# Group-1 LayerNorm statistics moved later in the attention prologue, on the scalar and Pool engines

A Trainium2 kernel in raw Bass, reviewed for correctness before it was run.

## The reference

~~~python
import numpy as np
import jax
import jax.numpy as jnp
def _softmax(x, axis=-1):
    return jax.nn.softmax(x, axis=axis)
def _gelu(x):
    return jax.nn.gelu(x, approximate=True)
def _silu(x):
    return jax.nn.silu(x)
def _sigmoid(x):
    return jax.nn.sigmoid(x)
def _layernorm(x, axis=-1, eps=1e-05):
    m = jnp.mean(x, axis=axis, keepdims=True)
    v = jnp.var(x, axis=axis, keepdims=True)
    return (x - m) / jnp.sqrt(v + eps)
def _scatter_add(tgt, idx, src, axis=0):
    return tgt.at[idx].add(src)
def _segment_sum(src, seg, n):
    return jax.ops.segment_sum(src, seg, n)
kernel_name = 'mk_flamingo_gated_d1_seqx_r4_15c073'
def setup_inputs(seed: int=0):
    np.random.seed(seed)
    _w = jnp.asarray
    def _rec_inputs():
        import jax
        import jax.numpy as jnp
        _rk = jax.random.key(seed)
        x = -0.0003929 + 0.9999 * jax.random.normal(jax.random.fold_in(_rk, 1), (4, 1024, 256), jnp.float32)
        _lenS = 1024 - jax.random.randint(jax.random.fold_in(_rk, 7), (4,), 0, max(1, 1024 // 4) + 1, jnp.int32)
        _lenS2 = 77 - jax.random.randint(jax.random.fold_in(_rk, 8), (4,), 0, max(1, 77 // 4) + 1, jnp.int32)
        _ctx_1024P = jax.random.normal(jax.random.fold_in(_rk, 11), (4, 16, 256), jnp.float32)
        _ctx_1024c = jax.random.dirichlet(jax.random.fold_in(_rk, 511), 0.3 * jnp.ones((16,), jnp.float32), (4, 77))
        _ctx_1024t = jnp.einsum('bsk,bkd->bsd', _ctx_1024c, _ctx_1024P)
        _ctx_1024t = _ctx_1024t * jax.lax.rsqrt(jnp.mean(jnp.square(_ctx_1024t)) + 1e-12) * 0.953939
        ctx_1024 = 2.81802e-05 + 1.00001 * (_ctx_1024t + 0.3 * jax.random.normal(jax.random.fold_in(_rk, 611), (4, 77, 256), jnp.float32))
        fside_1xSxS2_0 = 0.000675642 + 1.00031 * jax.random.normal(jax.random.fold_in(_rk, 12), (1, 1024, 77), jnp.float32)
        _g = jax.random.normal(jax.random.fold_in(_rk, 9001), (2, 1), jnp.float32)
        _g = jnp.sign(_g) * jnp.maximum(jnp.abs(_g), 1.0) + (_g == 0) * 1.0
        g_xattn = _g[0]
        g_ffn = _g[1]
        return (x, ctx_1024, fside_1xSxS2_0, g_xattn, g_ffn)
    x, ctx_1024, fside_1xSxS2_0, g_xattn, g_ffn = _rec_inputs()
    def _L0_xattn_setup():
        import jax, jax.numpy as jnp
        import numpy as np
        import math
        D = 256
        B, S = (8, 512)
        def _proj(x, W1, b1, W2, b2):
            h = jnp.einsum('bsd,od->bso', x, W1) + b1
            return jnp.einsum('bsd,od->bso', h, W2) + b2
        key = jax.random.key(seed)
        ks = jax.random.split(key, 8)
        q = jax.random.normal(ks[0], (B, S, D), dtype=jnp.float32)
        k = jax.random.normal(ks[1], (B, S, D), dtype=jnp.float32)
        v1 = jax.random.normal(ks[2], (B, S, D), dtype=jnp.float32)
        mask = jax.random.normal(ks[3], (1, S, S), dtype=jnp.float32)
        lim = 1.0 / math.sqrt(D)
        W1 = jax.random.uniform(ks[4], (D, D), jnp.float32, -lim, lim)
        b1 = jax.random.uniform(ks[5], (D,), jnp.float32, -lim, lim)
        W2 = jax.random.uniform(ks[6], (D, D), jnp.float32, -lim, lim)
        b2 = jax.random.uniform(ks[7], (D,), jnp.float32, -lim, lim)
        return {'q': q, 'k': k, 'v1': v1, 'mask': mask, 'W1': W1, 'b1': b1, 'W2': W2, 'b2': b2}
    _L0_xattn_all = _L0_xattn_setup()
    _L0_xattn_in = {k: v for k, v in _L0_xattn_all.items() if k in ('W1', 'b1', 'W2', 'b2')}
    del _L0_xattn_all
    def _L0_ffn_setup():
        import jax, jax.numpy as jnp
        import numpy as np
        B, S, DIM, FFN, E = (4, 512, 256, 1024, 8)
        key = jax.random.key(seed)
        k0, k1, k2, k3 = jax.random.split(key, 4)
        scale = 0.02
        return {'hidden_states': jax.random.normal(k0, (B, S, DIM), jnp.float32), 'router_w': jax.random.normal(k1, (DIM, E), jnp.float32) * scale, 'router_b': jnp.zeros((E,), jnp.float32), 'w1': jax.random.normal(k2, (E, DIM, 2 * FFN), jnp.float32) * scale, 'w2': jax.random.normal(k3, (E, FFN, DIM), jnp.float32) * scale}
    _L0_ffn_all = _L0_ffn_setup()
    _L0_ffn_in = {k: v for k, v in _L0_ffn_all.items() if k in ('router_w', 'router_b', 'w1', 'w2')}
    del _L0_ffn_all
    return {'x': x, 'ctx_1024': ctx_1024, 'fside_1xSxS2_0': fside_1xSxS2_0, 'g_xattn': g_xattn, 'g_ffn': g_ffn, 'L0_xattn_W1': _L0_xattn_in['W1'], 'L0_xattn_b1': _L0_xattn_in['b1'], 'L0_xattn_W2': _L0_xattn_in['W2'], 'L0_xattn_b2': _L0_xattn_in['b2'], 'L0_ffn_router_w': _L0_ffn_in['router_w'], 'L0_ffn_router_b': _L0_ffn_in['router_b'], 'L0_ffn_w1': _L0_ffn_in['w1'], 'L0_ffn_w2': _L0_ffn_in['w2']}
def reference(x, ctx_1024, fside_1xSxS2_0, g_xattn, g_ffn, L0_xattn_W1, L0_xattn_b1, L0_xattn_W2, L0_xattn_b2, L0_ffn_router_w, L0_ffn_router_b, L0_ffn_w1, L0_ffn_w2):
    import jax
    import jax.numpy as jnp
    def _L0_xattn_ref(q, k, v1, mask, W1, b1, W2, b2):
        import jax, jax.numpy as jnp
        import numpy as np
        import math
        D = 256
        B, S = (8, 512)
        def _proj(x, W1, b1, W2, b2):
            h = jnp.einsum('bsd,od->bso', x, W1) + b1
            return jnp.einsum('bsd,od->bso', h, W2) + b2
        qp = _proj(q, W1, b1, W2, b2)
        kp = _proj(k, W1, b1, W2, b2)
        scale = 1.0 / math.sqrt(qp.shape[-1])
        qk = jnp.einsum('bqd,bkd->bqk', qp, kp) * scale
        qk = qk + mask
        attn = jax.nn.softmax(qk, axis=-1)
        return jnp.einsum('bqk,bkd->bqd', attn, v1)
    def _L0_ffn_ref(hidden_states, router_w, router_b, w1, w2):
        import jax, jax.numpy as jnp
        import numpy as np
        B, S, DIM, FFN, E = (4, 512, 256, 1024, 8)
        b, s, d = hidden_states.shape
        x = hidden_states.reshape(-1, d)
        logits = x @ router_w + router_b
        route = jax.nn.softmax(logits, axis=1)
        max_prob = jnp.max(route, axis=1, keepdims=True)
        max_ind = jnp.argmax(route, axis=1)
        out = jnp.zeros_like(x)
        num_experts = w1.shape[0]
        for e in range(num_experts):
            h = x @ w1[e]
            a, g = jnp.split(h, 2, axis=1)
            y = jax.nn.silu(a) * g @ w2[e]
            out = jnp.where((max_ind == e)[:, None], y, out)
        out = out * max_prob
        return out.reshape(b, s, d)
    x = x + jnp.tanh(g_xattn[0]) * _L0_xattn_ref(_layernorm(x, axis=-1), ctx_1024, ctx_1024, fside_1xSxS2_0, L0_xattn_W1, L0_xattn_b1, L0_xattn_W2, L0_xattn_b2)
    x = x + jnp.tanh(g_ffn[0]) * _L0_ffn_ref(_layernorm(x, axis=-1), L0_ffn_router_w, L0_ffn_router_b, L0_ffn_w1, L0_ffn_w2)
    return x
_drawn_inputs = setup_inputs
def setup_inputs(seed=0):
    import zlib
    import numpy as np
    out = dict(_drawn_inputs(seed))
    spreads = {'L0_ffn_router_b': (0.0, 0.8)}
    factors = {'L0_xattn_b1': 8.0,
     'L0_xattn_W2': 3.224,
     'L0_xattn_b2': 8.0,
     'L0_ffn_router_w': 8.0,
     'L0_ffn_w1': 8.0,
     'L0_ffn_w2': 8.0}
    for name, (base, spread) in spreads.items():
        noise = np.random.default_rng([zlib.crc32(name.encode()), seed]).standard_normal(out[name].shape)
        drawn = base * np.exp(spread * noise) if base else spread * noise
        out[name] = jnp.asarray(drawn.astype(out[name].dtype))
    for name, factor in factors.items():
        out[name] = (out[name] * factor).astype(out[name].dtype)
    return out
~~~

## The kernel before

This version passed the check below.

Parts that the change does not touch are left out, as marked.

~~~python
from contextlib import ExitStack
import concourse.bass as bass
from concourse import mybir
FP32 = mybir.dt.float32
FP32R = mybir.dt.float32r
I32 = mybir.dt.int32
FP16 = mybir.dt.float16
ALU = mybir.AluOpType
ACT = mybir.ActivationFunctionType
AX = mybir.AxisListType
P = 128
def flamingo_block(nc, x, ctx_kv, mask, g_xattn, g_ffn, w1, b1, w2, b2, router_w, router_b, e_w1, e_w2, out):
    B, S, D = x.shape
    KEYS = ctx_kv.shape[1]
    E, _, F2 = e_w1.shape
    F = F2 // 2
    DC = D // P
    NG = S // P
    N = B * S
    NT = N // P
    KB = B * KEYS
    EPS = 1e-5
    SCALE = float(D) ** -0.5
    XW = D + E
    ROW = XW + 2
    KW = KEYS + E
    MIN_TILES = 3
    PIECES = 3
    PW = F2
    EW = PIECES * PW
    MAXT = NT + MIN_TILES * (E - 1)
    COLS = MAXT + 2
    HALF = 512
    HC = HALF // P
    HT = NT // 2
    FIRST = 3
    RES = 4
    RW = D + 1
# ... lines 39 to 43 left out
    rows = nc.dram_tensor("residual_rows", (N, ROW), FP32).ap()
# ... lines 45 to 48 left out
    with ExitStack() as top:
# ... lines 50 to 52 left out
        def sem(name):
            return top.enter_context(nc.semaphore(name))
# ... lines 55 to 66 left out
        x_stack = ExitStack()
        x_all = buffers(x_stack, nc.sbuf_tensor)("x_all", [P, NG, B, ROW])
        x_stack.close()
        slot_iota = sb1("slot_iota", [P, P, NT], FP16)
# ... lines 71 to 109 left out
        m_mean = sb0("m_mean", [P, 2, DC])
        x_seen = staging[:, DC * PW:DC * PW + B * D].rearrange("p (b d) -> p b d", b=B)
        x_sum = sb0("x_sum", [P, 2, B])
        x_square = sb0("x_square", [P, B])
        ctx_t = sb0("ctx_t", [P, DC, KB])
        m_t, m_c = (x_t[:, 1, k].rearrange("p (c d) -> p c d", c=DC) for k in range(2))
        b1_in = sb0("b1_in", [P, DC])
        b2_in = sb0("b2_in", [P, DC])
# ... lines 118 to 147 left out
        ps_s = [ps1(f"ps_s{k}", [P, 512]) for k in range(2)]
        ps_p = ps1("ps_p", [P, 512])
        ps_o = [ps1(f"ps_o{k}", [P, 512]) for k in range(3)]
        ps_l = ps_o[2]
# ... lines 152 to 193 left out
        mean_step = sem("mean_step")
        x_sum_step = sem("x_sum_step")
        m_psum = sem("m_psum")
        mc_psum = sem("mc_psum")
        mc_ready = sem("mc_ready")
# ... lines 199 to 207 left out
        vr_ready = sem("vr_ready")
        square_ready = sem("square_ready")
        bn1_ready = sem("bn1_ready")
        mv1_ready = sem("mv1_ready")
        pool_step = sem("pool_step")
        rstd1_ready = sem("rstd1_ready")
        mt_ready = sem("mt_ready")
        bias_ready = sem("bias_ready")
        tab_ready = sem("tab_ready")
# ... lines 217 to 230 left out
        x1_ready = sem("x1_ready")
        bn2_ready = sem("bn2_ready")
        mv2_ready = sem("mv2_ready")
        route_step = sem("route_step")
        route_pool = sem("route_pool")
        centered = sem("centered")
        gate_exp = sem("gate_exp")
        onehot_ready = sem("onehot_ready")
        ranks_psum = sem("ranks_psum")
        pos_ready = sem("pos_ready")
        gate_ready = sem("gate_ready")
        iotas_ready = sem("iotas_ready")
        hot_ready = sem("hot_ready")
        logits_ready = sem("logits_ready")
        gate_stored = sem("gate_stored")
        lists_step = sem("lists_step")
        lists_ready = sem("lists_ready")
        tables_ready = sem("tables_ready")
        w_hi_ready = sem("w_hi_ready")
        w_ready = sem("w_ready")
        idx_now_ready = sem("idx_now_ready")
        gathered = sem("gathered")
        res_ready = sem("res_ready")
        xnorm_ready = sem("xnorm_ready")
        xt_psum = sem("xt_psum")
        xhi_ready = sem("xhi_ready")
        xlo_ready = sem("xlo_ready")
        up_psum = [sem(f"up_psum{j}") for j in range(2)]
        silu_ready = [sem(f"silu_ready{j}") for j in range(2)]
        hidden_ready = [sem(f"hidden_ready{j}") for j in range(2)]
        ht_psum = [sem(f"ht_psum{j}") for j in range(2)]
        hhi_ready = [sem(f"hhi_ready{j}") for j in range(2)]
        hlo_ready = [sem(f"hlo_ready{j}") for j in range(2)]
        down_psum = [sem(f"down_psum{j}") for j in range(2)]
        out_ready = sem("out_ready")
        scattered = sem("scattered")
        W_CHUNK = PW // 2
        EARLY = 6
        QUARTERS = 4
        QW = PW // QUARTERS
        N_CHUNK = PIECES * PW // W_CHUNK
        block = top.enter_context(nc.Block())
        @block.sync
        def _(sp):
            sp.dma_start(w2_in[:], w2.rearrange("(c p) d -> p c d", p=P)).then_inc(w2_loaded, 16)
            sp.dma_start(ctx_in[:], ctx_kv.rearrange("b k d -> k b d")).then_inc(ctx_loaded, 16)
            sp.dma_start(w1_in[:], w1.rearrange("(c p) d -> p c d", p=P)).then_inc(w1_loaded, 16)
            for g in range(NG):
                sp.dma_start(x_all[:, g, :, 0:D], x_groups[g]).then_inc(x_loaded[g], 16)
            for k in range(PIECES):
                if k:
                    sp.wait_ge(piece_loaded, 16 * k)
                if k == DC:
                    sp.wait_ge(square_ready, 1)
                at = staging[:, k * PW:(k + 1) * PW]
                if k < DC:
                    sp.dma_start(at, e_w1_pieces[k]).then_inc(piece_loaded, 16)
                else:
                    sp.dma_start(at.rearrange("p (c n) -> p c n", n=D), e_w2_pieces[0]).then_inc(piece_loaded, 16)
            for g in range(NG):
                sp.wait_ge(rstd2_ready, g + 1)
                sp.dma_start(rows_groups[g], x_all[:, g]).then_inc(first_stored if g < FIRST else rows_stored, 16)
            sp.wait_ge(first_stored, 16 * FIRST)
            sp.wait_ge(rows_stored, 16 * (NG - FIRST))
            sp.wait_ge(gate_ready, 1)
            with nc.allow_non_contiguous_dma(reason="one gate per row"):
                for b in range(B):
                    sp.dma_start(rows_gate[b], gate[:].rearrange("p (s b o) -> p s b o", b=B, o=1)[:, :, b]).then_inc(gate_stored, 16)
            for p in range(PIECES, E * PIECES):
                e, k = divmod(p, PIECES)
                sp.wait_ge(w_ready, p + 1 - PIECES)
                sp.wait_ge(piece_loaded, 16 * p)
                at = staging[:, k * PW:(k + 1) * PW]
                if k < DC:
                    sp.dma_start(at, e_w1_pieces[e * DC + k]).then_inc(piece_loaded, 16)
                else:
                    sp.dma_start(at.rearrange("p (c n) -> p c n", n=D), e_w2_pieces[e]).then_inc(piece_loaded, 16)
        @block.gpsimd
        def _(pool):
            step = [0]
            def link(instruction):
                step[0] += 1
                instruction.then_inc(pool_step, 1)
                pool.wait_ge(pool_step, step[0])
            link(nc.gpsimd.memset(ident[:], 0.0))
            nc.gpsimd.affine_select(out=ident[:], in_=ident[:], compare_op=ALU.not_equal, fill=1.0, base=0,
                                    pattern=[[-1, P]], channel_multiplier=1).then_inc(consts_ready, 1)
            nc.gpsimd.memset(mean_of[:], 1.0 / D)
            nc.gpsimd.memset(minus_half[:], -0.5).then_inc(consts_ready, 1)
            nc.gpsimd.memset(restart[:], 1.0)
            link(nc.gpsimd.memset(not_before[:], 0.0))
            nc.gpsimd.memset(restart[:, :, 0], 0.0)
            nc.gpsimd.affine_select(out=not_before[:], in_=not_before[:], compare_op=ALU.is_gt, fill=-1.0, base=0,
                                    pattern=[[1, P]], channel_multiplier=-1)
            nc.gpsimd.memset(ones[:], 1.0)
            nc.gpsimd.iota(part_iota[:], [[0, 1]], base=0, channel_multiplier=1, allow_small_or_imprecise_dtypes=True)
            nc.gpsimd.iota(expert_m8[:], [[1, E]], base=-E, channel_multiplier=0, allow_small_or_imprecise_dtypes=True)
            token_of = token_v[:].rearrange("p (g b) -> p g b", b=B)
            for h in range(2):
                nc.gpsimd.iota(token_of[:, :, h * (B // 2):(h + 1) * (B // 2)], [[P, NG], [S, B // 2]],
                               base=h - (1 - h) * (N // 2), channel_multiplier=1,
                               allow_small_or_imprecise_dtypes=True).then_inc(consts_ready, 1)
            def norm1(first_group, end_group):
                n = (end_group - first_group) * B
                at = slice(first_group, end_group)
                if first_group == 1:
                    pool.wait_ge(square_ready, 1)
                    link(nc.gpsimd.tensor_scalar(var_eps1[:, 1], x_square[:], 1.0 / D, EPS, ALU.mult, ALU.add))
                else:
                    pool.wait_ge(mv1_ready, end_group if end_group == 1 else end_group - 1)
                    link(nc.gpsimd.tensor_scalar(var_eps1[:, at], mv1[:, at, :, 1], EPS, None, ALU.add))
                nc.gpsimd.tensor_tensor(out=rstd1[:, at], in0=var_eps1[:, at],
                                        in1=minus_half[:, 0:n].rearrange("p (g b) -> p g b", b=B),
                                        op=ALU.pow).then_inc(rstd1_ready, end_group - first_group)
            def mask1(g):
                if g == 0:
                    pool.wait_ge(mask_loaded, 16)
                    pool.wait_ge(bias_ready, 1)
                if g >= 2:
                    pool.wait_ge(masked_ready, g - 1)
                nc.gpsimd.tensor_tensor(out=mask_c[:, g % 2], in0=bias_c[:].rearrange("p (b k) -> p b k", b=B),
                                        in1=mask_in[:, g:g + 1, :].to_broadcast([P, B, KEYS]),
                                        op=ALU.add).then_inc(mask_c_ready, 1)
            def norm2(g):
                r = g % 2
                pool.wait_ge(mv2_ready, g + 1)
                link(nc.gpsimd.tensor_scalar(var_eps2[:, r], mv2[:, r, :, 1], EPS, None, ALU.add))
                link(nc.gpsimd.tensor_tensor(out=rstd2[:, g], in0=var_eps2[:, r], in1=minus_half[:, 0:B], op=ALU.pow))
                nc.gpsimd.tensor_copy(x_all[:, g, :, XW + 1], rstd2[:, g])
                nc.gpsimd.tensor_tensor(out=x_all[:, g, :, XW], in0=mv2[:, r, :, 0], in1=rstd2[:, g],
                                        op=ALU.mult).then_inc(rstd2_ready, 1)
                link(nc.gpsimd.tensor_tensor(out=logit_tmp[:], in0=x_all[:, g, :, D:XW],
                                             in1=rstd2[:, g].unsqueeze(2).to_broadcast([P, B, E]), op=ALU.mult))
                if g == 0:
                    pool.wait_ge(router_b_loaded, 16)
                nc.gpsimd.tensor_tensor(out=logits[:, g * B:(g + 1) * B], in0=logit_tmp[:],
                                        in1=router_b_all[:].unsqueeze(1).to_broadcast([P, B, E]),
                                        op=ALU.add).then_inc(logits_ready, 1)
            def low0(c):
                pool.wait_ge(w_hi_ready, c + 1)
                at = slice(c * W_CHUNK, (c + 1) * W_CHUNK)
                lo = nc.gpsimd.tensor_tensor(out=w_lo[:, at], in0=staging[:, at], in1=w_hi[:, at].bitcast(FP32),
                                             op=ALU.subtract)
                if c % 2:
                    lo.then_inc(w_ready, 1)
            for g in range(EARLY - 1):
                norm1(g, g + 1)
            mask1(0)
            mask1(1)
            norm1(EARLY - 1, EARLY)
            for i in range(NG + 2):
                if 2 <= i + 1 < NG:
                    mask1(i + 1)
                if i < NG - EARLY:
                    norm1(EARLY + i, EARLY + i + 1)
                if 0 <= i - 2 < NG:
                    norm2(i - 2)
                if 0 <= i - 1 < N_CHUNK:
                    low0(i - 1)
                if i == NG - 1:
                    pool.wait_ge(first_stored, 16 * FIRST)
                    nc.gpsimd.iota(slot_iota[:], [[1, P], [0, NT]], base=0, channel_multiplier=0,
                                   allow_small_or_imprecise_dtypes=True)
                    nc.gpsimd.iota(col_iota[:], [[1, COLS], [0, NT]], base=0, channel_multiplier=0,
                                   allow_small_or_imprecise_dtypes=True).then_inc(iotas_ready, 1)
            def gather_rows(t, index):
                pool.indirect_dma_start(x_sorted[:], None, rows, bass.IndirectOffsetOnAxis(ap=index, axis=0),
                                        bounds_check=last_row(t), oob_is_err=False).then_inc(gathered, 16)
            def last_row(t):
                return N - 1 if isinstance(t, int) else pool.snap((t >> 6) + (N - 1))
            pool.wait_ge(gate_stored, 16 * B)
            pool.wait_ge(lists_ready, 1)
            for t in range(3):
                if t:
                    pool.wait_ge(xnorm_ready, t)
                    pool.wait_ge(res_ready, t)
                gather_rows(t, idx_gather[:, t:t + 1])
            pool.wait_ge(lists_ready, 3)
            pool.wait_ge(tables_ready, 1)
            last_tile = pool.value_load(last_sorted[:, 0:1], min_val=E * MIN_TILES - 1, max_val=MAXT - 1)
            total = pool.snap(last_tile + 1)
            def index_copies(t):
                pool.wait_ge(gathered, t * 16 + 32)
                if not (isinstance(t, int) and t == 1):
                    pool.wait_ge(scattered, t * 16 - 16)
                nc.gpsimd.tensor_copy(idx_now[:, 0:1], idx_gather[:, bass.ds(t + 2, 1)]).then_inc(idx_now_ready, 1)
                nc.gpsimd.tensor_copy(idx_now[:, 1:2], idx_scatter[:, bass.ds(t - 1, 1)]).then_inc(idx_now_ready, 1)
                pool.wait_ge(idx_now_ready, t * 2)
            def scatter(t, tile_rows):
                limit = last_row(t)
                pool.wait_ge(out_ready, t + 2)
                pool.indirect_dma_start(out_rows, bass.IndirectOffsetOnAxis(ap=idx_now[:, 1:2], axis=0), tile_rows[:],
                                        None, bounds_check=limit, oob_is_err=False).then_inc(scattered, 16)
            def low_part(t):
                piece = pool.value_load(tile_piece[:, bass.ds(t, 1)], min_val=0, max_val=E * PIECES - 1)
                with pool.If(piece > 0):
                    src = pool.snap((piece % PIECES) * PW)
                    dst = pool.snap(((piece // PIECES) & 1) * EW + src)
                    pool.wait_ge(w_hi_ready, piece + (N_CHUNK - PIECES + 1))
                    for q in range(QUARTERS):
                        lo = nc.gpsimd.tensor_tensor(out=w_lo[:, bass.ds(dst + q * QW, QW)],
                                                     in0=staging[:, bass.ds(src + q * QW, QW)],
                                                     in1=w_hi[:, bass.ds(dst + q * QW, QW)].bitcast(FP32),
                                                     op=ALU.subtract)
                    lo.then_inc(w_ready, 1)
            def tile(t):
                index_copies(t)
                pool.wait_ge(xnorm_ready, t + 2)
                pool.wait_ge(res_ready, t + 2)
                gather_rows(t + 2, idx_now[:, 0:1])
                scatter(t - 1, out_tile)
                low_part(t)
            low_part(0)
            tile(1)
            with pool.Fori(2, total) as t:
                tile(t)
            pool.wait_ge(scattered, last_tile * 16)
            nc.gpsimd.tensor_copy(idx_now[:, 1:2], idx_scatter[:, bass.ds(last_tile, 1)]).then_inc(idx_now_ready, 1)
            pool.wait_ge(idx_now_ready, last_tile * 2 + 1)
            scatter(last_tile, out_last)
            pool.wait_ge(gathered, total * 16 + 32)
            pool.wait_ge(scattered, total * 16)
        @block.scalar
        def _(act):
            with nc.allow_non_contiguous_dma(reason="small vectors"):
                act.dma_start(b1_in[:], b1.rearrange("(c p) -> p c", p=P)).then_inc(b_loaded, 16)
                act.dma_start(b2_in[:], b2.rearrange("(c p) -> p c", p=P)).then_inc(b_loaded, 16)
            act.dma_start(router_in[:], router_w.rearrange("(c p) e -> p c e", p=P)).then_inc(router_loaded, 16)
            act.dma_start(gates_in[:, 0:1], g_xattn.partition_broadcast(P)).then_inc(gates_loaded, 16)
            act.dma_start(gates_in[:, 1:2], g_ffn.partition_broadcast(P)).then_inc(gates_loaded, 16)
            act.dma_start(mask_in[:], mask_groups).then_inc(mask_loaded, 16)
            act.dma_start(router_b_all[:], router_b.partition_broadcast(P)).then_inc(router_b_loaded, 16)
            act.wait_ge(ctxt_psum, 1)
            nc.scalar.copy(ctx_t[:, 0], ps_s[0][:, 0:KB]).then_inc(ctxt_ready[0], 1)
            act.wait_ge(gates_loaded, 32)
            nc.scalar.activation(tanh_g[:], gates_in[:], ACT.Tanh).then_inc(tanh_ready, 1)
            act.wait_ge(ctx_loaded, 16)
            act.wait_ge(tanh_ready, 1)
            nc.scalar.activation(values[:, :, 0:D], ctx_in[:], ACT.Copy, scale=tanh_g[0:KEYS, 0:1]).then_inc(values_ready, 1)
            act.wait_ge(x_loaded[1], 16)
            for b in range(B):
                last = nc.scalar.activation(x_seen[:, b], x_all[:, 1, b, 0:D], ACT.Copy, accum_out=x_sum[:, 0, b:b + 1])
            last.then_inc(x_sum_step, 1)
            act.wait_ge(m_psum, 1)
            nc.scalar.copy(m_t[:], ps_p[:].rearrange("p (c d) -> p c d", c=DC)).then_inc(mt_ready, 1)
            act.wait_ge(x_sum_step, 1)
            nc.scalar.mul(x_sum[:, 1], x_sum[:, 0], -1.0 / D).then_inc(x_sum_step, 1)
            act.wait_ge(x_sum_step, 2)
            for b in range(B):
                last = nc.scalar.activation(x_seen[:, b], x_all[:, 1, b, 0:D], ACT.Square, bias=x_sum[:, 1, b:b + 1],
                                            accum_out=x_square[:, b:b + 1])
            last.then_inc(square_ready, 1)
            def copy_xt(g):
                act.wait_ge(xt1_psum, g + 1)
                if g >= 2:
                    act.wait_ge(scores_psum, g - 1)
                for k in range(DC):
                    last = nc.scalar.copy(x_t[:, g % 2, k], ps_xt[k][:])
                last.then_inc(xt1_ready, 1)
            act.wait_ge(kp_psum, 1)
            act.wait_ge(bq_step, 1)
            nc.scalar.activation(kp_t[:, 0], ps_o[0][:, 0:KB], ACT.Identity, bias=bq[:, 0:1]).then_inc(kp_ready[0], 1)
            copy_xt(0)
            for dc in range(DC):
                act.wait_ge(keys_psum, dc + 1)
                nc.scalar.mul(keys_t[:, dc, :, 0:KEYS],
                              (ps_p, ps_o[1])[dc][:, 0:KB].rearrange("p (b k) -> p b k", b=B), SCALE).then_inc(keys_ready, 1)
            act.wait_ge(bias_psum, 1)
            nc.scalar.mul(bias_c[:], ps_s[1][:, 0:KB], SCALE).then_inc(bias_ready, 1)
            def high0(c):
                if c % 2 == 0:
                    act.wait_ge(piece_loaded, 16 * (c // 2 + 1))
                at = slice(c * W_CHUNK, (c + 1) * W_CHUNK)
                nc.scalar.copy(w_hi[:, at], staging[:, at]).then_inc(w_hi_ready, 1)
            def copy_pt(g):
                act.wait_ge(pt_psum, g + 1)
                if g >= 2:
                    act.wait_ge(attn_psum, B * (g - 1))
                nc.scalar.copy(probs_t[:, g % 2], ps_p[0:KEYS, :]).then_inc(pt_ready, 1)
            def softmax(g):
                r = g % 2
                act.wait_ge(max_ready, g + 1)
                if g >= 2:
                    act.wait_ge(pt_psum, g - 1)
                    act.wait_ge(inv_ready, g - 1)
                for b in range(B):
                    last = nc.scalar.activation(probs[:, r, b], masked[:, r, b], ACT.Exp, bias=neg_max[:, r, b:b + 1],
                                                accum_out=prob_sum[:, r, b:b + 1])
                last.then_inc(probs_ready, 1)
            for i in range(NG + 1):
                if i + 1 < NG:
                    copy_xt(i + 1)
                if 0 <= i - 1 < NG:
                    copy_pt(i - 1)
                if i < NG:
                    softmax(i)
                if i < N_CHUNK:
                    high0(i)
            act.wait_ge(centered, 1)
            nc.scalar.activation(work_e[:], work_b[:], ACT.Exp).then_inc(gate_exp, 1)
            act.wait_ge(tab_psum, 1)
            nc.scalar.copy(tables[:], ps_p[0:4, 0:P]).then_inc(tables_ready, 1)
            act.wait_ge(tables_ready, 1)
            last_tile = act.value_load(last_sorted[:, 0:1], min_val=E * MIN_TILES - 1, max_val=MAXT - 1)
            total = act.snap(last_tile + 1)
            def x_high(t):
                act.wait_ge(xt_psum, t + 1)
                nc.scalar.copy(xt_hi[:], px[:, 0:D].rearrange("p (k n) -> p k n", k=DC)).then_inc(xhi_ready, 1)
            def residual_copy(t):
                act.wait_ge(gathered, t * 16 + 16)
                act.wait_ge(gathered, t * 16 + 16)
                nc.scalar.copy(residual[:, bass.ds((t & (RES - 1)) * RW, RW)], x_sorted[:, 0:RW]).then_inc(res_ready, 1)
            def gate_half(t, j, start):
                act.wait_ge(up_psum[j], t + 1)
                if not start:
                    act.wait_ge(hidden_ready[j], t)
                nc.scalar.activation(silu[:, j], pa[j][:], ACT.Silu).then_inc(silu_ready[j], 1)
            def h_high(t, j, start):
                act.wait_ge(ht_psum[j], t + 1)
                if not start:
                    act.wait_ge(down_psum[j], t + j)
                nc.scalar.copy(ht_hi[:, j], ph[j][:]).then_inc(hhi_ready[j], 1)
            residual_copy(0)
            x_high(0)
            def tile(t, start):
                gate_half(t, 0, start)
                residual_copy(t + 1)
                act.wait_ge(up_psum[1], t + 1)
                x_high(t + 1)
                gate_half(t, 1, start)
                piece = act.value_load(tile_piece[:, bass.ds(t, 1)], min_val=0, max_val=E * PIECES - 1)
                first = act.value_load(tile_first[:, bass.ds(t, 1)], min_val=0, max_val=MAXT)
                h_high(t, 0, start)
                with act.If(piece > 0):
                    slot = ((piece // PIECES) & 1) * EW
                    src = (piece % PIECES) * PW
                    act.wait_ge(down_psum[1], first + 1)
                    act.wait_ge(piece_loaded, (piece + 1) * 16)
                    act.wait_ge(piece_loaded, (piece + 1) * 16)
                    nc.scalar.copy(w_hi[:, bass.ds(slot + src, PW)], staging[:, bass.ds(src, PW)]).then_inc(w_hi_ready, 1)
                h_high(t, 1, start)
            tile(0, True)
            with act.Fori(1, total) as t:
                tile(t, False)
        @block.vector
        def _(dve):
            def stats1(g):
                n = g + 1 if g < 1 else g
                dve.wait_ge(x_loaded[g], 16)
                for b in range(B):
                    last = nc.vector.bn_stats(bn1[:, g, b], x_all[:, g, b, 0:D])
                last.then_inc(bn1_ready, 1)
                dve.wait_ge(bn1_ready, n)
                for b in range(B):
                    last = nc.vector.bn_aggr(mv1[:, g, b], bn1[:, g, b])
                last.then_inc(mv1_ready, 1)
            dve.wait_ge(w2t_psum, 1)
            nc.vector.tensor_copy(w2_t[:], ps_o[0][:].rearrange("p (c d) -> p c d", c=DC)).then_inc(w2t_ready, 1)
            dve.wait_ge(ctxt_psum, 1)
            nc.vector.tensor_copy(ctx_t[:, 1], ps_s[1][:, 0:KB]).then_inc(ctxt_ready[1], 1)
            dve.wait_ge(router_mean_psum, 1)
            nc.vector.tensor_tensor(out=router_c[:], in0=router_in[:],
                                    in1=ps_xt[0][:, 0:E].unsqueeze(1).to_broadcast([P, DC, E]),
                                    op=ALU.subtract).then_inc(router_c_ready, 1)
            dve.wait_ge(router_c_ready, 1)
            nc.vector.tensor_copy(keys_t[:, :, :, KEYS:KW],
                                  router_c[:].unsqueeze(2).to_broadcast([P, DC, B, E])).then_inc(keys_ready, 1)
            stats1(0)
            dve.wait_ge(bq_psum, 1)
            nc.vector.tensor_tensor(out=bq[:], in0=ps_l[:, E:E + DC], in1=b2_in[:], op=ALU.add).then_inc(bq_step, 1)
            dve.wait_ge(bq_step, 1)
            nc.vector.tensor_copy(bq_wide[:], bq[:].unsqueeze(2).to_broadcast([P, DC, P])).then_inc(bq_step, 1)
            dve.wait_ge(mc_psum, 1)
            m_wide = ps_o[1][:].rearrange("p (c d) -> p c d", c=DC)
            nc.vector.tensor_reduce(m_mean[:, 0], m_wide, AX.X, ALU.add).then_inc(mean_step, 1)
            dve.wait_ge(mean_step, 1)
            nc.vector.tensor_scalar(m_mean[:, 1], m_mean[:, 0], 1.0 / D, None, ALU.mult).then_inc(mean_step, 1)
            dve.wait_ge(mean_step, 2)
            nc.vector.tensor_tensor(out=m_c[:], in0=m_wide, in1=m_mean[:, 1].unsqueeze(2).to_broadcast([P, DC, D]),
                                    op=ALU.subtract).then_inc(mc_ready, 1)
            dve.wait_ge(kp_psum, 1)
            nc.vector.tensor_scalar(kp_t[:, 1], ps_s[0][:, 0:KB], bq[:, 1:2], None, ALU.add).then_inc(kp_ready[1], 1)
            stats1(2)
            stats1(3)
            stats1(4)
            stats1(5)
            def router_values():
                dve.wait_ge(vr_psum, 1)
                nc.vector.tensor_scalar(values[:, :, D:XW], ps_l[0:KEYS, 16:16 + B * E].rearrange("p (b e) -> p b e", b=B),
                                        tanh_g[0:KEYS, 0:1], None, ALU.mult).then_inc(vr_ready, 1)
            def mask_and_max(g):
                r = g % 2
                scored = ps_s[r][:, 0:B * KW].rearrange("p (b k) -> p b k", b=B)
                dve.wait_ge(scores_psum, g + 1)
                dve.wait_ge(mask_c_ready, g + 1)
                if g >= 2:
                    dve.wait_ge(probs_ready, g - 1)
                dve.wait_ge(rstd1_ready, g + 1)
                for b in range(B):
                    last = nc.vector.scalar_tensor_tensor(out=masked[:, r, b], in0=scored[:, b, 0:KEYS],
                                                          scalar=rstd1[:, g, b:b + 1], in1=mask_c[:, r, b],
                                                          op0=ALU.mult, op1=ALU.add)
                last.then_inc(masked_ready, 1)
                nc.vector.tensor_copy(x_all[:, g, :, D:XW], scored[:, :, KEYS:KW]).then_inc(x_logits_ready, 1)
                dve.wait_ge(masked_ready, g + 1)
                nc.vector.tensor_reduce(neg_max[:, r], masked[:, r], AX.X, ALU.max, negate=True).then_inc(max_ready, 1)
            def invert_sums(g):
                r = g % 2
                dve.wait_ge(probs_ready, g + 1)
                nc.vector.reciprocal(prob_inv[:, r], prob_sum[:, r]).then_inc(inv_ready, 1)
                dve.wait_ge(inv_ready, g + 1)
            def add_attention(g):
                r = g % 2
                dve.wait_ge(x_logits_ready, g + 1)
                for b in range(B):
                    dve.wait_ge(attn_psum, B * g + b + 1)
                    nc.vector.scalar_tensor_tensor(out=x_all[:, g, b, 0:XW], in0=ps_o[(B * g + b) % 3][:, 0:XW],
                                                   scalar=prob_inv[:, r, b:b + 1], in1=x_all[:, g, b, 0:XW],
                                                   op0=ALU.mult, op1=ALU.add).then_inc(x1_ready, 1)
            def stats2(g):
                r = g % 2
                dve.wait_ge(x1_ready, B * (g + 1))
                for b in range(B):
                    last = nc.vector.bn_stats(bn2[:, r, b], x_all[:, g, b, 0:D])
                last.then_inc(bn2_ready, 1)
                dve.wait_ge(bn2_ready, g + 1)
# ... lines 657 to 661 left out
            for i in range(NG + 2):
# ... lines 663 to 668 left out
                if i == 0:
                    router_values()
                if i < NG - EARLY:
                    stats1(EARLY + i)
            step = [0]
            def link(instruction):
# ... lines 675 to 802 left out
        def _(pe):
            mm = nc.tensor.matmul
            def transpose_tokens(g):
# ... lines 806 to 808 left out
                for k in range(DC):
                    for b in range(B):
                        last = nc.tensor.transpose(ps_xt[k][:, b * P:(b + 1) * P], x_all[:, g, b, k * P:(k + 1) * P],
                                                   ident[:])
                last.then_inc(xt1_psum, 1)
# ... lines 814 to 833 left out
            for dc in range(DC):
                for k in range(DC):
                    last = mm(ps_p[:, dc * D:(dc + 1) * D], w1_in[:, k, dc * P:(dc + 1) * P], w2_t[:, k], start=k == 0,
                              stop=k == DC - 1)
            last.then_inc(m_psum, 1)
            pe.wait_ge(b_loaded, 32)
            for oc in range(DC):
# ... lines 841 to 843 left out
            last.then_inc(bq_psum, 1)
            pe.wait_ge(mt_ready, 1)
            for oc in range(DC):
                for dc in range(DC):
                    last = nc.tensor.transpose(ps_o[1][:, oc * D + dc * P:oc * D + (dc + 1) * P],
                                               m_t[:, dc, oc * P:(oc + 1) * P], ident[:])
            last.then_inc(mc_psum, 1)
            for k in range(DC):
                pe.wait_ge(ctxt_ready[k], 1)
            for oc in range(DC):
                for k in range(DC):
                    last = mm((ps_o[0], ps_s[0])[oc][:, 0:KB], m_t[:, k, oc * P:(oc + 1) * P], ctx_t[:, k], start=k == 0,
                              stop=k == DC - 1)
            last.then_inc(kp_psum, 1)
# ... lines 858 to 862 left out
            for dc in range(DC):
                for k in range(DC):
                    last = mm((ps_p, ps_o[1])[dc][:, 0:KB], m_c[:, k, dc * P:(dc + 1) * P], kp_t[:, k], start=k == 0,
                              stop=k == DC - 1)
                last.then_inc(keys_psum, 1)
# ... lines 868 to 871 left out
            def transpose_probs(g):
# ... lines 873 to 875 left out
                for b in range(B):
                    last = nc.tensor.transpose(ps_p[0:KEYS, b * P:(b + 1) * P], probs[:, g % 2, b], ident[:])
                last.then_inc(pt_psum, 1)
            def scores(g):
# ... lines 880 to 928 left out
            pe.wait_ge(tab_ready, 1)
            nc.tensor.transpose(ps_p[0:4, 0:P], tab[:], ident[:]).then_inc(tab_psum, 1)
            def transpose_x(t):
                pe.wait_ge(xnorm_ready, t + 1)
# ... lines 933 to 1006 left out
_INS = ['x', 'ctx_1024', 'fside_1xSxS2_0', 'g_xattn', 'g_ffn', 'L0_xattn_W1', 'L0_xattn_b1', 'L0_xattn_W2',
        'L0_xattn_b2', 'L0_ffn_router_w', 'L0_ffn_router_b', 'L0_ffn_w1', 'L0_ffn_w2']
def kernel(**inputs):
# ... lines 1010 to 1014 left out
    for name in _INS:
        a = np.ascontiguousarray(inputs[name])
        arrays[f"in_{name}"] = a
        args.append(nc.dram_tensor(f"in_{name}", a.shape, mybir.dt.from_np(a.dtype), kind="ExternalInput").ap())
    x = inputs["x"]
    args.append(nc.dram_tensor("out_0", x.shape, mybir.dt.from_np(np.dtype("float32")), kind="ExternalOutput").ap())
# ... lines 1021 to 1024 left out
~~~

## The change

The change shortens the prologue's critical path on the scalar engine. The copy of the combined weight product `m_t` now runs before the group-1 sums, and the group-1 squares run only after the keys and `bias_c` are out. Pool matches this by computing the reciprocal deviations of groups 0, 2 and 3 first, then building the first two masks, and only then handling group 1 (which waits for the squares) and groups 4 and 5. The attention loop then has its keys, bias and first masks sooner.

~~~diff
--- before.py
+++ after.py
@@ -372,13 +372,14 @@
                 lo = nc.gpsimd.tensor_tensor(out=w_lo[:, at], in0=staging[:, at], in1=w_hi[:, at].bitcast(FP32),
                                              op=ALU.subtract)
                 if c % 2:
                     lo.then_inc(w_ready, 1)
-            for g in range(EARLY - 1):
+            for g in (0, 2, 3):
                 norm1(g, g + 1)
             mask1(0)
             mask1(1)
-            norm1(EARLY - 1, EARLY)
+            for g in (1, 4, 5):
+                norm1(g, g + 1)
             for i in range(NG + 2):
                 if 2 <= i + 1 < NG:
                     mask1(i + 1)
                 if i < NG - EARLY:
@@ -466,21 +467,14 @@
             nc.scalar.activation(tanh_g[:], gates_in[:], ACT.Tanh).then_inc(tanh_ready, 1)
             act.wait_ge(ctx_loaded, 16)
             act.wait_ge(tanh_ready, 1)
             nc.scalar.activation(values[:, :, 0:D], ctx_in[:], ACT.Copy, scale=tanh_g[0:KEYS, 0:1]).then_inc(values_ready, 1)
+            act.wait_ge(m_psum, 1)
+            nc.scalar.copy(m_t[:], ps_p[:].rearrange("p (c d) -> p c d", c=DC)).then_inc(mt_ready, 1)
             act.wait_ge(x_loaded[1], 16)
             for b in range(B):
                 last = nc.scalar.activation(x_seen[:, b], x_all[:, 1, b, 0:D], ACT.Copy, accum_out=x_sum[:, 0, b:b + 1])
             last.then_inc(x_sum_step, 1)
-            act.wait_ge(m_psum, 1)
-            nc.scalar.copy(m_t[:], ps_p[:].rearrange("p (c d) -> p c d", c=DC)).then_inc(mt_ready, 1)
-            act.wait_ge(x_sum_step, 1)
-            nc.scalar.mul(x_sum[:, 1], x_sum[:, 0], -1.0 / D).then_inc(x_sum_step, 1)
-            act.wait_ge(x_sum_step, 2)
-            for b in range(B):
-                last = nc.scalar.activation(x_seen[:, b], x_all[:, 1, b, 0:D], ACT.Square, bias=x_sum[:, 1, b:b + 1],
-                                            accum_out=x_square[:, b:b + 1])
-            last.then_inc(square_ready, 1)
             def copy_xt(g):
                 act.wait_ge(xt1_psum, g + 1)
                 if g >= 2:
                     act.wait_ge(scores_psum, g - 1)
@@ -496,8 +490,15 @@
                 nc.scalar.mul(keys_t[:, dc, :, 0:KEYS],
                               (ps_p, ps_o[1])[dc][:, 0:KB].rearrange("p (b k) -> p b k", b=B), SCALE).then_inc(keys_ready, 1)
             act.wait_ge(bias_psum, 1)
             nc.scalar.mul(bias_c[:], ps_s[1][:, 0:KB], SCALE).then_inc(bias_ready, 1)
+            act.wait_ge(x_sum_step, 1)
+            nc.scalar.mul(x_sum[:, 1], x_sum[:, 0], -1.0 / D).then_inc(x_sum_step, 1)
+            act.wait_ge(x_sum_step, 2)
+            for b in range(B):
+                last = nc.scalar.activation(x_seen[:, b], x_all[:, 1, b, 0:D], ACT.Square, bias=x_sum[:, 1, b:b + 1],
+                                            accum_out=x_square[:, b:b + 1])
+            last.then_inc(square_ready, 1)
             def high0(c):
                 if c % 2 == 0:
                     act.wait_ge(piece_loaded, 16 * (c // 2 + 1))
                 at = slice(c * W_CHUNK, (c + 1) * W_CHUNK)
~~~

## The check

The check is the build for the chip, then a run in the instruction-level simulator with its race detector on. The run must end, and the outputs must be finite and agree with the reference within bounds. The ways it can end:

A. it passes
B. a data race: two accesses to the same memory (SBUF, PSUM or DRAM) that nothing orders, a PSUM bank conflict among them
C. a semaphore race: a wait that different increments can meet, or an increment or clear that is not ordered with a wait and can change what the wait sees
D. deadlock or hang: instructions wait on each other for ever, whether the build finds the cycle, the simulator stops, or the run times out
E. NaN or inf turns up in an output or on the way
F. wrong values: finite, but they differ from the reference by more than the check allows
G. a read of memory that was never written or still holds another tile's data, or an access out of bounds
H. the build refuses the kernel: no space, an operand or instruction that the hardware rules do not allow, or a check of the builder such as low-precision accumulation
I. the chip stops the program with an error

## The review, before the run

**`rstd1` and `rstd1_ready` (highest risk).** Pool writes `rstd1[:, at]` in `norm1`, and each call adds `end_group - first_group` = 1 to `rstd1_ready`. DVE reads `rstd1[:, g, b:b + 1]` in `mask_and_max(g)` after `dve.wait_ge(rstd1_ready, g + 1)`. That wait identifies a group by position, so it holds only if the groups finish in the order 0, 1, 2, and so on.

The old order was 0 to 5. The new order gives these counts:
- `norm1(0)` brings it to 1, `norm1(2)` to 2, `norm1(3)` to 3.
- `mask1(0)` and `mask1(1)` follow.
- `norm1(1)` brings it to 4, `norm1(4)` to 5, `norm1(5)` to 6.

Against the DVE waits:
- g=0 needs 1, met by `norm1(0)`: right.
- g=1 needs 2, met by `norm1(2)`; group 1 is written only at count 4.
- g=2 needs 3, met by `norm1(3)`, after group 2: right.
- g=3 needs 4, g=4 needs 5, g=5 needs 6: right. From group 6 on the old order returns.

**Does another wait cover g=1?** `mask_c_ready` >= 2 comes from `mask1(1)`, which Pool issues before `norm1(1)`, so it does not. `scores_psum` >= 2 comes from PE after `copy_xt(1)`. On ACT that copy now follows the squares, so the scores are ordered after `square_ready`. `square_ready` only lets Pool start `norm1(1)`; the `tensor_scalar`, its `link` and the `pow` still have to run. In the code shown, no Pool increment after that `pow` reaches DVE before `mask_and_max(1)`. `probs_ready` is waited on only for g >= 2, and `stats1(6)` waits only on loads and on DVE itself. The write of `rstd1[:, 1]` and its read are therefore unordered.

**Likely timing.** After the squares, ACT still makes two 512-column copies and PE still runs the scores, roughly 1.5 to 2 µs. Pool needs two tiny operations, provided its two masks are done. The simulated read probably comes after the write and sees good values, so NaN or a never-written read is less likely than a race report. A detector that credits the wait only with the increment reaching 2 will see the pair unordered.

**Semaphore race.** All `rstd1_ready` increments come from Pool in one program order. The wait names the wrong increment, but no competing increments meet it.

**Deadlock.** ACT reaches the squares after `bias_psum`, and that chain (PE, plus DVE for `mc_ready`, `kp_t` and `bq`) shows no need of `square_ready` or of group 1's `rstd1`. Pool waits for `bias_ready`, then `square_ready`, in the order ACT produces them. SP holds piece 2 for `square_ready`, but its x loads are already issued. `high0(4)`, which needs piece 2, comes later on ACT. No cycle found.

**`mv1_ready`.** Stats run 0, 2, 3, 4, 5. `norm1(2)` waits for 2, `norm1(3)` for 3, `norm1(4)` for 4 and `norm1(5)` for 5: right.

**`x_seen` in `staging`.** ACT writes it in both passes, and SP overwrites it only after `sp.wait_ge(square_ready, 1)`: safe.

**`x_all[:, 1]`.** The late squares read columns 0:D. `mask_and_max(1)` writes D:XW. `add_attention(1)` rewrites 0:D only after `softmax(1)`, which follows the squares on ACT: safe.

**`m_t`, `m_c` in `x_t[:, 1]`.** The `m_t` copy still waits for `m_psum`. `copy_xt(1)` still follows the `kp_psum`, `keys_psum` and `bias_psum` waits: safe.

**`x_sum`, `x_square`.** The `x_sum_step` waits of 1 and 2 moved with their users, and Pool reads `x_square` after `square_ready`: safe.

**Build and numerics.** No shape, dtype, allocation or formula changes. `link` numbers its steps in emission order.

Least trust: `dve.wait_ge(rstd1_ready, g + 1)` at g=1.

Chances: A 0.10, B 0.80, C 0.02, D 0.02, E 0.01, F 0.02, G 0.02, H 0.005, I 0.005.

Forecast: B

## The result

The version failed with a data race.

~~~text
RaceCondition: Single-core race (core 0)
READ(rstd1) without proper synchronization with prior op WRITE(rstd1) which is Pool instruction #28, but this READ is only synchronized with Pool instructions through #26.
Prior Instruction I-195 :  PL TensorTensor wait:S[pool_step]>=6 out=[dt.float32@rstd1_set+4:[[32, 128], [1, 4]]] in=[dt.float32@var_eps1_set+4:[[32, 128], [1, 4]], dt.float32@minus_half_set:[[12, 128], [1, 4]]] op=AluOpType.pow  update:S[rstd1_ready]++1
Current Instruction I-1136 : DVE TensorScalarPtr wait:S[rstd1_ready]>=2 out=[dt.float32@masked_set+308:[[616, 128], [1, 77]]] in=[dt.float32@ps_s1_set:[[512, 128], [1, 77]], dt.float32@rstd1_set+4:[[32, 128], [1, 1]], dt.float32@mask_c_set+308:[[616, 128], [1, 77]]] op0=AluOpType.mult reverse0=False op1=AluOpType.add reverse1=False apply_transpose=False is_tensor_scalar_addr=False is_scalar_tensor_tensor=True is_tensor_tensor_scan=False negate_second_output=False 
~~~

## The repair

A later version passed the same check. Against the failing version:

~~~diff
--- before.py
+++ after.py
@@ -260,18 +260,19 @@
         hidden_ready = [sem(f"hidden_ready{j}") for j in range(2)]
         ht_psum = [sem(f"ht_psum{j}") for j in range(2)]
         hhi_ready = [sem(f"hhi_ready{j}") for j in range(2)]
         hlo_ready = [sem(f"hlo_ready{j}") for j in range(2)]
         down_psum = [sem(f"down_psum{j}") for j in range(2)]
         out_ready = sem("out_ready")
         scattered = sem("scattered")
         W_CHUNK = PW // 2
         EARLY = 6
+        X_ORDER = (0, 2, 3, 1, 4, 5, 6, 7)
         QUARTERS = 4
         QW = PW // QUARTERS
         N_CHUNK = PIECES * PW // W_CHUNK
         block = top.enter_context(nc.Block())
         @block.sync
         def _(sp):
             sp.dma_start(w2_in[:], w2.rearrange("(c p) d -> p c d", p=P)).then_inc(w2_loaded, 16)
             sp.dma_start(ctx_in[:], ctx_kv.rearrange("b k d -> k b d")).then_inc(ctx_loaded, 16)
             sp.dma_start(w1_in[:], w1.rearrange("(c p) d -> p c d", p=P)).then_inc(w1_loaded, 16)
@@ -367,23 +368,23 @@
                                         in1=router_b_all[:].unsqueeze(1).to_broadcast([P, B, E]),
                                         op=ALU.add).then_inc(logits_ready, 1)
             def low0(c):
                 pool.wait_ge(w_hi_ready, c + 1)
                 at = slice(c * W_CHUNK, (c + 1) * W_CHUNK)
                 lo = nc.gpsimd.tensor_tensor(out=w_lo[:, at], in0=staging[:, at], in1=w_hi[:, at].bitcast(FP32),
                                              op=ALU.subtract)
                 if c % 2:
                     lo.then_inc(w_ready, 1)
-            for g in (0, 2, 3):
+            for g in X_ORDER[:3]:
                 norm1(g, g + 1)
             mask1(0)
             mask1(1)
-            for g in (1, 4, 5):
+            for g in X_ORDER[3:EARLY]:
                 norm1(g, g + 1)
             for i in range(NG + 2):
                 if 2 <= i + 1 < NG:
                     mask1(i + 1)
                 if i < NG - EARLY:
                     norm1(EARLY + i, EARLY + i + 1)
                 if 0 <= i - 2 < NG:
                     norm2(i - 2)
                 if 0 <= i - 1 < N_CHUNK:
@@ -620,19 +621,19 @@
                 nc.vector.tensor_scalar(values[:, :, D:XW], ps_l[0:KEYS, 16:16 + B * E].rearrange("p (b e) -> p b e", b=B),
                                         tanh_g[0:KEYS, 0:1], None, ALU.mult).then_inc(vr_ready, 1)
             def mask_and_max(g):
                 r = g % 2
                 scored = ps_s[r][:, 0:B * KW].rearrange("p (b k) -> p b k", b=B)
                 dve.wait_ge(scores_psum, g + 1)
                 dve.wait_ge(mask_c_ready, g + 1)
                 if g >= 2:
                     dve.wait_ge(probs_ready, g - 1)
-                dve.wait_ge(rstd1_ready, g + 1)
+                dve.wait_ge(rstd1_ready, X_ORDER.index(g) + 1)
                 for b in range(B):
                     last = nc.vector.scalar_tensor_tensor(out=masked[:, r, b], in0=scored[:, b, 0:KEYS],
                                                           scalar=rstd1[:, g, b:b + 1], in1=mask_c[:, r, b],
                                                           op0=ALU.mult, op1=ALU.add)
                 last.then_inc(masked_ready, 1)
                 nc.vector.tensor_copy(x_all[:, g, :, D:XW], scored[:, :, KEYS:KW]).then_inc(x_logits_ready, 1)
                 dve.wait_ge(masked_ready, g + 1)
                 nc.vector.tensor_reduce(neg_max[:, r], masked[:, r], AX.X, ALU.max, negate=True).then_inc(max_ready, 1)
             def invert_sums(g):
~~~

## Which parts matter

Each of these was run through the same check:

- only the part of the repair at lines 269 to 269 (from `QUARTERS = 4`) of the failing version: failed with a data race, as before
- the repair without its part at lines 376 to 376 (from `for g in (0, 2, 3):`) of the failing version: passed the check
- the repair without its part at lines 380 to 380 (from `for g in (1, 4, 5):`) of the failing version: passed the check
- the repair without its part at lines 629 to 629 (from `dve.wait_ge(rstd1_ready, g + 1)`) of the failing version: failed with a data race, as before

## Why

**The fault.** `rstd1_ready` is a plain count, and `mask_and_max(g)` reads it as a group number: `dve.wait_ge(rstd1_ready, g + 1)`. That holds only while Pool finishes the groups in the order 0, 1, 2 and so on. The version before did, with `for g in range(EARLY - 1):` and then `norm1(EARLY - 1, EARLY)`.

The change made Pool run `for g in (0, 2, 3):`, then `mask1(0)` and `mask1(1)`, then `for g in (1, 4, 5):`. Each `norm1(g, g + 1)` adds 1. The count is 1 after group 0, 2 after group 2, 3 after group 3 and 4 after group 1. It is 5 after group 4 and 6 after group 5. The DVE line was left as it was.

At g=1 the wait asks for 2, and the `pow` of group 2 meets that. Group 1 is written only with the fourth increment. The other early groups come out right: 0 waits for 1, 2 for 3, 3 for 4, 4 for 5 and 5 for 6, each at or after its own increment. Group 1 is the only one exposed.

**The message.**
- The write is a `pow` to `rstd1_set+4`, four columns wide. With four batches to a group, that is group 1.
- It waits for `S[pool_step]>=6`. Pool's links before that point are the `ident` memset, the `not_before` memset, and one each for `norm1(0)`, `norm1(2)`, `norm1(3)` and `norm1(1)`. The sixth belongs to `norm1(1)`.
- The read is the DVE instruction that writes `masked_set+308`, which is 4 x 77, so r = 1 and b = 0. It reads `ps_s1_set` and `rstd1_set+4` and carries `wait:S[rstd1_ready]>=2`. That is `mask_and_max(1)`, first batch.

The write is Pool #28 and the read is ordered only through #26. In code order the `pow` follows its `tensor_scalar`, which follows `mask1(1)`. The DVE wait on `mask_c_ready` for 2 covers `mask1(1)` and nothing later. This fits #26 being `mask1(1)`, though how the tool numbers Pool instructions is not shown.

`scores_psum` does not close the gap. Through ACT it can order the read after `square_ready`, but that only lets `norm1(1)` start.

**The repair.** `dve.wait_ge(rstd1_ready, X_ORDER.index(g) + 1)` is the cure. With `X_ORDER = (0, 2, 3, 1, 4, 5, 6, 7)` the wait becomes 4 for g=1, 2 for g=2 and 3 for g=3, and stays g + 1 for the rest. Each group now waits for the increment on its own `pow`, so this is real ordering and not a silenced check.

The runs agree. Without this line the repair fails as before, and the definition of `X_ORDER` alone fails as before. The definition is needed because the wait names it, as do the two Pool loops of the repair.

The two Pool loops, `X_ORDER[:3]` and `X_ORDER[3:EARLY]`, expand to the same groups as the failing version. Leaving out either one still passes. They tie the order and the wait to one tuple and cure nothing.

The changes on ACT, that is the earlier `m_t` copy and the later squares, are untouched by the repair and pass with it.

**Not settled.** The message calls the write the prior instruction and the read the current one, but whether that is their order in simulated time is not shown, so it is open whether the values would have been wrong.

## On a chip

It could do harm on a chip: the skill's "Trainium Architecture — The Big Picture" says that engines run in parallel and synchronize only through semaphores, and in the code no semaphore orders this Pool write before the DVE read. If Pool is late, group 1's scores are scaled by whatever `rstd1[:, 1]` held before, and nothing in the code shown checks for it. How often that timing would occur is not shown.

## The review in hindsight

The review named the fault and its letter. The deciding step was to write out the running count in the new order and set it against each wait: "g=1 needs 2, met by `norm1(2)`; group 1 is written only at count 4." It then tested the other waits before the read. It found that `mask_c_ready` stops at `mask1(1)`, and that `square_ready` only lets `norm1(1)` start. The tool's gap between #28 and #26 is consistent with this.

One part rests on less. The figure "roughly 1.5 to 2 µs" and the claim that the simulated read "probably comes after the write" were estimates, and the result does not settle them. The forecast did not depend on them, except for how little it gave to E, F and G.

## What to carry to other kernels

When a change reorders the producers behind a counting semaphore, write out the count after each increment and recheck every wait that uses an index such as `g + 1` as if it named an item. Here five of the six early groups stayed covered and only group 1, moved behind groups 2 and 3, was exposed. Check too whether another wait truly covers the late write: a semaphore that lets the producer start does not order its result. Deriving the wait's count from the tuple that gives the order cured this case.
